# A change to a kernel

A Trainium2 kernel in raw Bass. Each change is traced through the code before it is run; then its result is given, and at the end why.

## The inputs

The reference program's inputs, by name, type and shape:

~~~text
L0_attn_a_x: float32 [4, 512, 256]
L0_attn_a_log_decay: float32 [16]
L0_attn_a_Wq: float32 [256, 256]
L0_attn_a_Wk: float32 [256, 256]
L0_attn_a_Wv: float32 [256, 256]
L0_attn_a_Wo: float32 [256, 256]
L0_attn_a_Wg1: float32 [256, 16]
L0_attn_a_Wg2: float32 [16, 256]
L0_attn_a_norm_w: float32 [256]
L0_attn_b_Wq: float32 [256, 256]
L0_attn_b_Wk: float32 [256, 64]
L0_attn_b_Wv: float32 [256, 64]
L0_attn_b_Wout: float32 [256, 256]
L0_ffn_gate_weight: float32 [32, 256]
L0_ffn_gate_up_proj: float32 [32, 192, 256]
L0_ffn_down_proj: float32 [32, 256, 96]
~~~

## The kernel

This version passes the check below. Parts that the changes do not touch are left out, as marked.

~~~python
from contextlib import ExitStack, contextmanager
import concourse.bass as bass
import numpy as np
from concourse import mybir
F32 = mybir.dt.float32
F32R = mybir.dt.float32r
I32 = mybir.dt.int32
U32 = mybir.dt.uint32
ALU = mybir.AluOpType
ACT = mybir.ActivationFunctionType
AX = mybir.AxisListType
P = 128
B, N, D = 4, 512, 256
# ... lines 14 to 16 left out
H, HD = 16, 16
# ... lines 18 to 33 left out
RESULTS = 22
LATER = 11
RESULTS_AT = PARTS_AT - RESULTS * 2 * D * 4
TILES = NT * RANKS + E
# ... lines 38 to 45 left out
    def sem(name):
        given.append(nc.alloc_semaphore(name))
        return given[-1]
# ... lines 49 to 56 left out
class Placer:
    def __init__(self, area, use):
        self.area, self.use, self.at = area, use, area.start
    def take(self, name, shape, dt):
        size = int(np.prod(shape[1:])) * 4
        v = self.area.nc.alloc_sbuf_tensor_at(f"{self.use}_{name}", shape, dt, offset=self.at)
        self.at += (size + 31) // 32 * 32
        assert self.at <= self.area.end
# ... lines 65 to 70 left out
    def __init__(self, eng, sem, base=0):
        self.eng, self.sem, self.base, self.n = eng, sem, base, 0
# ... lines 73 to 84 left out
    for i, (s, m, sp, mp) in enumerate(pairs):
# ... lines 86 to 89 left out
def lightning(nc, X, ident, ps, d, routing, xs_dram, tables_loaded, first_loads, x_loaded):
    HH = H // KD
    QUADS = H // 4
    UNITS = QUADS * TT
# ... lines 94 to 97 left out
    FINAL = 2 * QUADS + 2
    BY_ACT = 40
    with ExitStack() as ctx:
# ... lines 101 to 103 left out
        def sem(n):
            return signal(f"a_{n}")
# ... lines 106 to 168 left out
        y_ready, y_added = sem("y_ready"), sem("y_added")
        bank_front, banks_route, bank_y, bank_turned = 0, [ps[:, 1, :]] * 4, 2, 3
# ... lines 171 to 194 left out
        def scatters_at(unit):
            for f in range(B - 1):
                at = 2 * (unit - (f + 1) * UNITS - FINAL - routing.PLACED)
                if 0 <= at < routing.ALL:
                    yield f, at
                    yield f, at + 1
# ... lines 201 to 203 left out
        def front_of(s, g):
            if isinstance(g, int) and g == 0:
                return ps[:, (bank_front, bank_y, bank_turned)[(s - 1) % 3], :]
# ... lines 207 to 211 left out
        def split_loaded(eng, loads, loaded):
            eng.wait_ge(loaded, 16 * len(loads))
            for w, raw, _ in loads:
                nc.scalar.copy(w.hi[:, :, :], raw[:, :, :]).then_inc(w_hi_done, 1)
# ... lines 216 to 232 left out
        def _(pe):
# ... lines 234 to 322 left out
            def finish(n, q, b):
                c = TT * b + n
                if q == 1 and exists(c - 3):
# ... lines 326 to 328 left out
                    product(nc, ps[:, bank_y, D:2 * D], [og_t[:, k, :] for k in range(KD)],
                            [w_o[:, k, :] for k in range(KD)], True, True).then_inc(y_ready, 1)
# ... lines 331 to 338 left out
                if q == 3 and exists(c - 2):
# ... lines 340 to 342 left out
                    for k in range(KD):
                        ins = nc.tensor.transpose(ps[:, bank_y, k * P:(k + 1) * P],
# ... lines 345 to 377 left out
        def _(act):
            def project(s, g, h):
                front, cols = front_of(s, g), slice(h * W, (h + 1) * W)
                if s == 1:
                    act.wait_ge(norm.turned, KD * (g + 1))
                    nc.scalar.copy(xt.hi[:, :, :],
# ... lines 384 to 392 left out
                if s == 4:
                    act.wait_ge(g1_ready, g + 1)
                    nc.scalar.copy(g1[:, :], front[:, 0:W]).then_inc(g1_sb, 1)
# ... lines 396 to 407 left out
            def finish(n, q, b):
                c = TT * b + n
                if q == 0 and exists(c - 1):
# ... lines 411 to 413 left out
                    nc.scalar.copy(o_t[:, (n - 1) % 2, :], ps[:, bank_o, :]).then_inc(o_sb, 1)
                if q == 3 and exists(c - 2):
                    act.wait_ge(og_turned, c - 1)
                    if some(c - 2):
                        act.wait_ge(y_ready, c - 2)
                    nc.scalar.copy(og_t.hi[:, :, :],
                                   ps[:, bank_y, 0:D].rearrange("p (k n) -> p k n", k=KD)).then_inc(og_hi, 1)
# ... lines 421 to 518 left out
        def _(dve):
# ... lines 520 to 569 left out
            def finish(n, q, b):
                c = TT * b + n
                if q == 0 and exists(c - 3):
                    dve.wait_ge(og_hi, c - 2)
                    nc.vector.tensor_tensor(og_t.lo[:, :, :], ps[:, bank_y, 0:D].rearrange("p (k n) -> p k n", k=KD),
                                            og_t.hi[:, :, :].bitcast(F32), ALU.subtract).then_inc(og_lo, 1)
                if q == 2 and exists(c - 3):
                    dve.wait_ge(y_ready, c - 2)
                    x = X[:, bass.ds(c - 3, 1), :]
                    nc.vector.tensor_tensor(x, x, ps[:, bank_y, D:2 * D][:, None, :], ALU.add).then_inc(y_added, 1)
# ... lines 580 to 652 left out
class Norm:
# ... lines 654 to 656 left out
        def sem(n):
            return signal(f"{name}_{n}")
# ... lines 659 to 701 left out
    def high(self, eng, f, k, xt, bank):
        eng.wait_ge(self.turned, KD * f + k + 1)
        self.nc.scalar.copy(xt.hi[:, k, :], bank[:, 0:self.tiles * P]).then_inc(self.hi_ready, 1)
# ... lines 705 to 724 left out
class Routing:
    STEPS = 15
    PLACED = 13
# ... lines 728 to 732 left out
        def sem(n):
            return signal(f"{name}_{n}")
# ... lines 735 to 764 left out
        self.before = sb("before", [P, TT + 1, E])
# ... lines 766 to 822 left out
        nc, ps = self.nc, banks
# ... lines 824 to 851 left out
    def scalar(self, act, step, f, banks):
        nc = self.nc
        if step in (4, 5):
            k = step - 4
            act.wait_ge(self.turned, KD * f + k + 1)
            nc.scalar.copy(self.xt[:, k, :], banks[k]).then_inc(self.xt_ready, 1)
# ... lines 858 to 980 left out
        for n, (after, tiles) in enumerate(PHASES):
# ... lines 982 to 1060 left out
            steps.settle()
            steps(nc.vector.tensor_reduce(self.row[:, :], both(self.own), AX.X, ALU.add))
            steps(nc.vector.tensor_tensor(self.valid[:, :], self.valid[:, :], tables.shift[:, :], ALU.mult))
            steps.settle()
            steps(nc.vector.tensor_tensor(self.row[:, :], self.row[:, :], self.valid[:, :], ALU.add))
            if final:
                steps(nc.vector.tensor_scalar(self.pads[:, :], self.count[:, 0, :], -1.0, None, ALU.add))
            else:
                steps(nc.vector.tensor_scalar(flat(self.used), flat(self.since), -1.0, float(tiles), ALU.mult, ALU.add))
                steps.settle()
                steps(nc.vector.tensor_tensor(flat(self.used), flat(self.used), flat(self.avail), ALU.min))
                steps.settle()
                for q in range(Q):
                    steps(nc.vector.scalar_tensor_tensor(out=self.done_tiles[:, :], in0=self.used[:, q, :], scalar=0.0,
                                                         in1=self.done_tiles[:, :], op0=ALU.max, op1=ALU.add))
                    steps.settle()
            steps.settle()
            steps(nc.vector.tensor_copy(self.tab[:, n, 0:2], self.eid[:, :]))
            nc.vector.tensor_tensor(self.tab[:, n, 2:4], self.row[:, :], tables.dummy[:, :], ALU.add).then_inc(self.listed, 1)
        self.lst_n = steps.n
    def wait_tiles(self, eng, n):
        eng.wait_ge(self.listed, n + 1)
class Results:
    RING = 2
    FOLDS = RANKS.bit_length()
    def __init__(self, nc, sem, X, ys, slots, parts, y_dram):
        self.nc, self.X, self.ys, self.slots, self.parts, self.y_dram = nc, X, ys, slots, parts, y_dram
        self.scattered = [sem(f"scattered{i}") for i in range(RESULTS)]
        self.loaded = [sem(f"loaded{i}") for i in range(self.RING)]
        self.folded, self.added = sem("folded"), sem("added")
    def at(self, u):
        return (u - TILES // 2) % RESULTS
    def wait_free(self, eng, u):
        if u >= RESULTS:
            eng.wait_ge(self.scattered[self.at(u)], 32 * (u // RESULTS))
    def wait_scattered(self, eng, pairs):
        for u in range(max(0, pairs - RESULTS), pairs):
            eng.wait_ge(self.scattered[self.at(u)], 32 * (u // RESULTS + 1))
    def scatter(self, pool, u):
        i = self.at(u)
        for j in range(2):
            self.nc.gpsimd.indirect_dma_start(
                self.y_dram, bass.IndirectOffsetOnAxis(self.slots[:, i, j:j + 1].bitcast(U32), 0), self.ys[:, i, j, :],
                None, bounds_check=NT * P * RANKS - 1, oob_is_err=False).then_inc(self.scattered[i], 16)
    def load(self, sp, t):
        if t >= self.RING:
            sp.wait_ge(self.added, t - self.RING + 1)
        rows = self.y_dram[t * P * RANKS:(t + 1) * P * RANKS, :].rearrange("(p r) n -> p r n", r=RANKS)
        sp.dma_start(self.parts[:, t % self.RING, :, :], rows).then_inc(self.loaded[t % self.RING], 16)
    def add(self, dve, t):
        dve.wait_ge(self.loaded[t % self.RING], 16 * (t // self.RING + 1))
        parts, left = self.parts[:, t % self.RING, :, :], RANKS
        for fold in range(self.FOLDS):
            pairs, left = left // 2, (left + 1) // 2
            self.nc.vector.tensor_tensor(parts[:, 0:pairs, :], parts[:, 0:pairs, :], parts[:, left:left + pairs, :],
                                         ALU.add).then_inc(self.folded, 1)
            dve.wait_ge(self.folded, self.FOLDS * t + fold + 1)
        self.nc.vector.tensor_tensor(self.X[:, t, :], self.X[:, t, :], parts[:, 0, :], ALU.add).then_inc(self.added, 1)
def experts(nc, ident, ps, name, routing, w_gu, w_d, xs_dram, results, steps_at, scatters_at, results_at, loads_at,
            adds_at, out_rows, wait_weights):
    RING = 8
    PAIRS = TILES // 2
    LAST = len(PHASES) - 1
    GU = 2 * INTER
    FLUSH = 4
    PADS_AT = 18
    PADS = 4
    LOADED = [COVERED[sum(t >= n for n in (2 * TT, 3 * TT, 3 * TT + TT // 2))] // 2 for t in range(NT)]
    with ExitStack() as ctx:
        signal = ctx.enter_context(signals(nc))
        def sb(n, shape, dt=F32):
            return ctx.enter_context(nc.sbuf_tensor(f"{name}_{n}", shape, dt))
        def sem(n):
            return signal(f"{name}_{n}")
        xs = sb("xs", [P, RING, 2, ROW])
        xts = sb("xts", [P, 2, 2 * KD * P])
        gate = sb("gate", [P, 2, 2, INTER])
        h = sb("h", [P, 2, 2, P])
        hts = sb("hts", [P, 2, 2 * P])
        loaded = [sem(f"loaded{i}") for i in range(RING)]
# ... lines 1141 to 1146 stand in the diff
        starts = [sum(tiles for _, tiles in PHASES[:n]) // 2 for n in range(len(PHASES))]
        assert nc.sbuf_base <= RESULTS_AT
        block = ctx.enter_context(nc.Block())
        def place(u):
            n = max(n for n, start in enumerate(starts) if start <= u)
            return n, u - starts[n]
        def from_list(eng, engine, u, first, most):
            n, at = place(u)
            if at == 0:
                routing.wait_tiles(eng, n)
            return nc.values_load_multi_w_load_instructions(
                routing.tab[at:at + 1, n, first:first + 2], engines=[engine], min_val=0, max_val=most,
                skip_runtime_bounds_check_because="the list is clipped to the experts and their rows")[1]
        def experts_of(eng, engine, u):
            return from_list(eng, engine, u, 0, E - 1)
        def rows_of(sp, u):
            return from_list(sp, mybir.EngineType.SP, u, 2, STORED - P)
        @block.sync
        def _(sp):
            def load(u):
                n, at = place(u)
                if at == 0:
                    for f in range(PHASES[n][0] + 1):
                        sp.wait_ge(routing.scattered[f], 16 * routing.ALL)
                    if n == LAST:
# ... lines 1172 to 1177 stand in the diff
                if first == 0:
                    routing.wait_tiles(sp, LAST)
                for e in range(first, first + count):
                    row = nc.values_load(routing.pads[0:1, e:e + 1], engines=[mybir.EngineType.SP], min_val=0,
                                         max_val=DUMMY - P,
                                         skip_runtime_bounds_check_because="an expert has at most every token")
                    sp.dma_start(xs_dram[bass.ds(row, P), :],
                                 routing.tables.pad_rows[:, :]).then_inc(pads_stored, 16)
            def load_results(t):
                if t == 0 or LOADED[t] > LOADED[t - 1]:
                    results.wait_scattered(sp, LOADED[t])
                results.load(sp, t)
                if out_rows is not None and t >= results.RING:
                    store(t - results.RING)
            def store(t):
                sp.wait_ge(results.added, t + 1)
                sp.dma_start(out_rows[:, t, :], results.X[:, t, :]).then_inc(out_stored, 16)
            wait_weights(sp)
            for u in range(PAIRS + 6 * TT):
                if u < PAIRS:
                    load(u)
                if PADS_AT <= u < PADS_AT + E // PADS:
                    store_pads(PADS * (u - PADS_AT), PADS)
                for t in loads_at(u):
                    load_results(t)
            if out_rows is not None:
                for t in range(NT - results.RING, NT):
                    store(t)
                sp.wait_ge(out_stored, 16 * NT)
        @block.tensor
        def _(pe):
            def turn(u):
                pe.wait_ge(loaded[u % RING], 32 * (u // RING + 1))
                if u >= 2:
                    pe.wait_ge(xt_sb, u - 1)
                for j in range(2):
                    for k in range(KD):
                        o = (KD * j + k) * P
                        ins = nc.tensor.transpose(ps[:, bank_x[u % 2], o:o + P], xs[:, u % RING, j, k * P:(k + 1) * P],
                                                  ident[:, :])
                ins.then_inc(turned, 1)
            def gate_up(u):
                experts = experts_of(pe, mybir.EngineType.PE, u)
                pe.wait_ge(xt_sb, u + 1)
                if u >= 2:
                    pe.wait_ge(h_ready, u - 1)
                for j in range(2):
                    for k in range(KD):
                        o = (KD * j + k) * P
                        ins = nc.tensor.matmul(ps[:, bank_gu[u % 2], j * GU:(j + 1) * GU], xts[:, u % 2, o:o + P],
                                               w_gu[:, k, bass.ds(experts[j] * GU, GU)], start=(k == 0),
                                               stop=(k == KD - 1))
                ins.then_inc(gu_ready, 1)
                return experts
            def turn_hidden(u):
                pe.wait_ge(h_ready, u + 1)
                if u >= 1:
                    pe.wait_ge(ht_sb, u)
                for j in range(2):
                    ins = nc.tensor.transpose(ps[:, bank_h, j * P:(j + 1) * P], h[:, u % 2, j, :], ident[:, :])
                ins.then_inc(h_turned, 1)
            def down(u, experts):
# ... lines 1240 to 1245 stand in the diff
                ins.then_inc(down_ready, 1)
            held = {}
            wait_weights(pe)
            for u in range(PAIRS + FLUSH):
                if u < PAIRS:
                    turn(u)
                if 0 <= u - 1 < PAIRS:
                    held[u - 1] = gate_up(u - 1)
                if 0 <= u - 2 < PAIRS:
                    turn_hidden(u - 2)
                if 0 <= u - 3 < PAIRS:
                    down(u - 3, held.pop(u - 3))
                for step, f in steps_at(u):
                    routing.tensor(pe, step, f, bank_route)
        @block.scalar
        def _(act):
            def keep_x(u):
                act.wait_ge(turned, u + 1)
                if u >= 2:
                    act.wait_ge(gu_ready, u - 1)
                nc.scalar.copy(xts[:, u % 2, :], ps[:, bank_x[u % 2], :]).then_inc(xt_sb, 1)
            def silu(u):
                act.wait_ge(gu_ready, u + 1)
                if u >= 2:
                    act.wait_ge(h_ready, u - 1)
                src = ps[:, bank_gu[u % 2], 0:2 * GU].rearrange("p (j n) -> p j n", j=2)[:, :, 0:INTER]
                nc.scalar.activation(gate[:, u % 2, :, :], src, ACT.Silu).then_inc(silu_done, 1)
            def keep_hidden(u):
                act.wait_ge(h_turned, u + 1)
                if u >= 2:
                    act.wait_ge(down_ready, u - 1)
                nc.scalar.copy(hts[:, u % 2, :], ps[:, bank_h, 0:2 * P]).then_inc(ht_sb, 1)
# ... lines 1278 to 1285 stand in the diff
                if 0 <= u - 1 < PAIRS:
                    silu(u - 1)
                if 0 <= u - 4 < PAIRS:
                    keep_result(u - 4)
                if 0 <= u - 2 < PAIRS:
                    keep_hidden(u - 2)
                for step, f in steps_at(u):
                    routing.scalar(act, step, f, bank_route)
        @block.vector
        def _(dve):
            def gated(u):
                experts = experts_of(dve, mybir.EngineType.DVE, u)
                dve.wait_ge(loaded[u % RING], 32 * (u // RING + 1))
                results.wait_free(dve, u)
                i = results.at(u)
                for j in range(2):
                    nc.vector.tensor_copy(results.slots[:, i, j:j + 1], xs[:, u % RING, j, bass.ds(experts[j] + D + E, 1)])
                dve.wait_ge(silu_done, u + 1)
                if u >= 2:
                    dve.wait_ge(h_turned, u - 1)
                else:
                    dve.wait_ge(h_zero, 1)
                for j in range(2):
                    share = xs[:, u % RING, j, bass.ds(experts[j] + D, 1)]
                    up = ps[:, bank_gu[u % 2], j * GU + INTER:(j + 1) * GU]
# ... lines 1311 to 1318 stand in the diff
                    routing.vector(dve, step, f, bank_route)
                for t in adds_at(u):
                    results.add(dve, t)
        @block.gpsimd
        def _(pool):
            for u in range(PAIRS + FLUSH):
                for step, f in steps_at(u):
                    routing.gpsimd(pool, step, f)
                for f, k in scatters_at(u):
# ... lines 1328 to 1333 stand in the diff
def attention(nc, X, ident, ps, d, area, turned_area, routing, xs_dram, results, load_down):
    PAIRS = H // 2
    SRC = 4 * HD
    GROUP = TT * 2
    UNITS = KV * GROUP
    ROT = D + KV * HD
    HEADS = H + KV
    STEPS = UNITS // 2
    RING = 4
    LATE = 5
    TURNS = 26
    AFTER = (1, 3, 4)
    with ExitStack() as ctx:
        signal = ctx.enter_context(signals(nc))
        def sb(n, shape, dt=F32):
            return ctx.enter_context(nc.sbuf_tensor(f"b_{n}", shape, dt))
        def sem(n):
            return signal(f"b_{n}")
        w_qkv, w_qkv_raw = loaded_parts(nc, ctx, "b_w_qkv", [P, KD * QKV])
        wqkv = Parts(*(w.rearrange("p (k n) -> p k n", k=KD) for w in (w_qkv.hi[:, :], w_qkv.lo[:, :])))
        w_out, w_out_raw = loaded_parts(nc, ctx, "b_w_out", [P, KD, D])
        cos = sb("cos", [P, TT, HD])
        sin = sb("sin", [P, TT, HD])
        ahead = Placer(area, "b")
        xt = Parts(sb("xt_hi", [P, KD, N], F32R), sb("xt_lo", [P, KD, N], F32R))
        work = ahead.take("work", [P, TT * H * SRC], F32)
        raw = ahead.take("raw", [P, TT, QKV], F32)
        k_stack = ahead.take("k_stack", [P, TT * KV, 2 * SRC], F32)
        v_pad = sb("v_pad", [P, TT, KV, PAD])
        ssq = sb("ssq", [P, 2, TT])
        mean_sq = sb("mean_sq", [P, 2, TT])
        rrms = sb("rrms", [P, 2, TT])
        root = sb("root", [P, 2, TT])
        xn = work[:, 0:TT * D].rearrange("p (t n) -> p t n", t=TT)
        norm = Norm(nc, sb, signal, "ln", xn)
        q_t = sb("q_t", [P, PAIRS, N], F32R)
        k_t = sb("k_t", [P, KV, N], F32R)
        assert nc.sbuf_base <= RESULTS_AT + (RESULTS - LATER) * 2 * D * 4
        probs = sb("probs", [P, RING, 2, N])
        enc = sb("enc", [P, N])
        rsum = sb("rsum", [P, TT, G])
        heads = sb("heads", [P, TT, D])
        in_turn = Placer(turned_area, "b_turned")
        heads_t = Parts(in_turn.take("hi", [P, KD, 2 * P], F32R), in_turn.take("lo", [P, KD, 2 * P], F32R))
        assert nc.sbuf_base <= PARTS_AT
        term1 = work[:, 0:TT * ROT].rearrange("p (t n) -> p t n", t=TT)
        term2 = work[:, TT * ROT:2 * TT * ROT].rearrange("p (t n) -> p t n", t=TT)
        squares = work[:, 2 * TT * ROT:3 * TT * ROT].rearrange("p (t n) -> p t n", t=TT)
        q_stack = work[:, :].rearrange("p (r c) -> p r c", c=SRC)
        vec, const_loaded, zeroed, root_set = sem("vec"), sem("const_loaded"), sem("zeroed"), sem("root_set")
        qkv_ready, qkv_sb, squares_done = sem("qkv_ready"), sem("qkv_sb"), sem("squares_done")
        mean_ready, rrms_ready, rotated = sem("mean_ready"), sem("rrms_ready"), sem("rotated")
        q_hi, k_hi, q_stacked, k_stacked = sem("q_hi"), sem("k_hi"), sem("q_stacked"), sem("k_stacked")
        q_turned, k_turned, q_parts, k_parts = sem("q_turned"), sem("k_turned"), sem("q_parts"), sem("k_parts")
        v_copied = sem("v_copied")
        logits_ready, exp_done, values_done = sem("logits_ready"), sem("exp_done"), sem("values_done")
        enc_sb, enc_turned, rsum_ready, head_ready = (sem("enc_sb"), sem("enc_turned"), sem("rsum_ready"),
                                                      sem("head_ready"))
        heads_turned, heads_hi, heads_lo = sem("heads_turned"), sem("heads_hi"), sem("heads_lo")
        y_ready, y_added = sem("y_ready"), sem("y_added")
        w_loaded, w_hi_done, w_lo_done = sem("w_loaded"), sem("w_hi_done"), sem("w_lo_done")
        VEC = norm.steps + 6 * TT
        FINISH = 10
        bank_values, bank_out = 6, 7
        banks_route = [ps[:, 4, :], ps[:, 5, :], ps[:, 4, :], ps[:, 7, :]]
        ROUTE = {10: 0, 11: 1, 12: 2, 16: 4, 17: 5, 18: 6, 20: 7, 22: 8, 24: 9, 26: 10, 29: 11, 30: 12, 31: 13}
        ROUTE_LAST = {10: 0, 11: 1, 12: 2, 13: 4, 14: 5, 15: 6, 16: 7, 17: 8, 18: 9, 19: 10, 21: 11, 22: 12, 23: 13, 24: 14}
        LATE_PAIRS = range(TILES // 2 - LATER, TILES // 2)
        block = ctx.enter_context(nc.Block())
        consts = [(w_out_raw[:, :, :].rearrange("p k n -> p (k n)"), d["Wout"]),
                  (cos[:, :, :].rearrange("p t n -> p (t n)"), d["cos"]),
                  (sin[:, :, :].rearrange("p t n -> p (t n)"), d["sin"])]
        raw_q = raw[:, :, 0:D]
        raw_k = raw[:, :, D:ROT]
        q_rows = q_stack.rearrange("p (t h) c -> p t h c", t=TT)
        k_rows = k_stack[:, :, :].rearrange("p (t g) (r s e) -> p t g r s e", t=TT, r=4, s=2)
        def by_head(v):
            return v.rearrange("p t (h e) -> p t h e", e=HD)
        def first(b):
            return isinstance(b, int) and b == 0
# ... lines 1414 to 1429 left out
        def slots_of(spans, slot):
            at = 0
            for begin, end, each in spans:
                if begin <= slot < end:
                    return range(at + (slot - begin) * each, at + (slot - begin + 1) * each)
                at += (end - begin) * each
# ... lines 1436 to 1457 left out
        def _(sp):
# ... lines 1459 to 1461 left out
            for t in range(TT, NT):
                if t == 3 * TT:
                    results.wait_scattered(sp, TILES // 2)
                results.load(sp, t)
            sp.wait_ge(q_turned, PAIRS * B)
# ... lines 1467 to 1470 left out
        def _(pe):
            def prepare(slot, f):
                if slot == 6:
                    if not first(f):
                        pe.wait_ge(q_parts, PAIRS * f)
# ... lines 1476 to 1489 left out
            def turn(f, i):
# ... lines 1491 to 1496 left out
                elif turn_bank(f, i) == turn_bank(f, i - 1):
                    pe.wait_ge(q_parts, PAIRS * f + i)
# ... lines 1499 to 1511 left out
            def logits(u, b):
                g, st, jp = u // GROUP, u // 2 % TT, u % 2
                if u % GROUP == 0:
                    pe.wait_ge(q_parts, PAIRS * b + 2 * g + 2)
# ... lines 1516 to 1526 left out
            def values(i, b):
# ... lines 1528 to 1533 left out
                for j in range(G):
                    ins = nc.tensor.matmul(ps[j * PAD:(j + 1) * PAD, bank_values, :], v_pad[:, st, g, :],
                                           probs[:, (2 * i + j // 2) % RING, j % 2, :], start=(st == 0),
# ... lines 1537 to 1562 left out
            def project(y, b):
# ... lines 1564 to 1570 left out
                ins.then_inc(y_ready, 1)
# ... lines 1572 to 1582 left out
            def body(b, more):
                for u in range(UNITS):
                    logits(u, b)
                    if u >= RING - 1 and u % 2 == 1:
# ... lines 1587 to 1597 left out
                    for step, f in steps_at(u, b):
                        if step == 4:
                            pe.wait_ge(qkv_sb, TT * min(b + 2, B))
                            pe.wait_ge(q_parts, PAIRS * (b + 1))
# ... lines 1602 to 1612 left out
        def _(act):
            def prepare(slot, f):
# ... lines 1615 to 1617 left out
                if 10 <= slot < 10 + TT:
# ... lines 1619 to 1622 left out
                    nc.scalar.copy(raw[:, t, :], ps[:, 4 + t % 2, 0:QKV]).then_inc(qkv_sb, 1)
                if slot == 21:
                    act.wait_ge(rotated, f + 1)
                    nc.scalar.copy(q_rows[:, :, :, 0:HD].bitcast(F32R), by_head(raw_q)).then_inc(q_hi, 1)
                if slot == 22:
                    nc.scalar.copy(q_rows[:, :, :, HD:2 * HD].bitcast(F32R), by_head(raw_q)).then_inc(q_hi, 1)
                if slot == 23:
                    for r in range(4):
                        nc.scalar.copy(k_rows[:, :, :, r, 0, :].bitcast(F32R), by_head(raw_k)).then_inc(k_hi, 1)
                if TURNS < slot <= TURNS + LATE:
                    q_out(f, slot - TURNS - 1)
            def q_out(f, i):
                act.wait_ge(q_turned, PAIRS * f + i + 1)
                nc.scalar.copy(q_t[:, i, :], ps[:, turn_bank(f, i), :]).then_inc(q_parts, 1)
            def finish(slot, b):
                if slot in (5, 8):
                    y = 0 if slot == 5 else 1
                    act.wait_ge(heads_turned, 2 * b + y + 1)
                    if y == 1:
                        act.wait_ge(y_ready, 2 * b + 1)
                    nc.scalar.copy(heads_t.hi[:, :, :],
                                   heads_bank(y, b).rearrange("p (k n) -> p k n", k=KD)).then_inc(heads_hi, 1)
            def body(b, more):
                for u in range(UNITS):
# ... lines 1647 to 1653 left out
                    if u == 0 and first(b):
                        results.wait_scattered(act, TILES // 2)
                    if u >= RING or not first(b):
                        act.wait_ge(values_done, STEPS * b + u // 2 - 1)
                    nc.scalar.activation(probs[:, u % RING, :, :], ps[:, 2 * (u % 2):2 * (u % 2) + 2, :], ACT.Exp,
# ... lines 1659 to 1662 left out
            nc.scalar.copy(w_qkv.hi[:, :], w_qkv_raw[:, :]).then_inc(w_hi_done, 1)
# ... lines 1664 to 1666 left out
            nc.scalar.copy(w_out.hi[:, :, :], w_out_raw[:, :, :]).then_inc(w_hi_done, 1)
# ... lines 1668 to 1671 left out
        def _(pool):
# ... lines 1673 to 1684 left out
            def body(b, more):
                for u in range(UNITS):
# ... lines 1687 to 1690 left out
                    for v in results_at(u, b):
                        results.scatter(pool, v)
# ... lines 1693 to 1702 left out
            for slot in range(UNITS):
                prepare(slot, 0)
                for v in results_at(slot, -1):
                    results.scatter(pool, v)
            batches(body)
        @block.vector
        def _(dve):
# ... lines 1710 to 1726 left out
            def prepare(slot, f, done):
                steps = Steps(dve, vec, f * VEC)
                steps.n = done
                if slot == 0:
                    dve.wait_ge(results.added, TT * (f + 1))
                    norm.statistics(dve, steps, f, x_of(f))
                if slot == 5:
                    if not first(f):
                        dve.wait_ge(q_turned, PAIRS * f)
# ... lines 1736 to 1799 left out
            def add_out(y, b):
                dve.wait_ge(y_ready, 2 * b + y + 1)
# ... lines 1802 to 1819 left out
            def body(b, more):
                done = 0
                for u in range(UNITS):
# ... lines 1823 to 1838 left out
                    for t in adds_at(u, b):
                        results.add(dve, t)
            done = 0
            routing.set_constants()
            for slot in range(UNITS):
                for t in adds_at(slot, -1):
                    results.add(dve, t)
# ... lines 1846 to 1858 left out
def program(nc, d, out):
    x_rows = d["x"].rearrange("b (t p) n -> p (b t) n", p=P)
    out_rows = out.rearrange("b (t p) n -> p (b t) n", p=P)
    with ExitStack() as ctx:
# ... lines 1863 to 1865 left out
        X = sb("X", [P, NT, D])
        ident = sb("ident", [P, P])
        ps = ctx.enter_context(nc.psum_tensor("ps", [P, 8, N], F32))
# ... lines 1869 to 1879 left out
        y_dram = nc.dram_tensor("result_rows", (NT * P * RANKS, D), F32, kind="Internal").ap()
        slots = sb("result_slots", [P, RESULTS, 2], I32)
        ys = nc.alloc_sbuf_tensor_at("ys", [P, RESULTS, 2, D], F32, offset=RESULTS_AT)
        parts = nc.alloc_sbuf_tensor_at("parts", [P, Results.RING, RANKS, D], F32, offset=PARTS_AT)
# ... lines 1884 to 1911 left out
        def scatters_at(u, scattered):
# ... lines 1913 to 1916 left out
            at = 2 * (u - Routing.PLACED)
            if left <= u and 0 <= at < Routing.ALL:
                yield B - 1, at
                yield B - 1, at + 1
# ... lines 1921 to 1929 left out
        def sums_at(u, last):
            first, count = (62, NT) if last else (66, TT)
            at = u - first
            if at >= 0 and at % 2 == 0 and at // 2 < count:
                yield at // 2
# ... lines 1935 to 1940 left out
        for use in ("f", "g"):
            with signals(nc) as of_routing, ExitStack() as held:
# ... lines 1943 to 1946 left out
                results = Results(nc, lambda n: signal(f"{use}_result_{n}"), X, ys, slots, parts, y_dram)
# ... lines 1948 to 1954 left out
                experts(nc, ident, ps, use, routing, w_gu, w_d[use], xs_dram, results, steps_at,
# ... lines 1956 to 1958 left out
                held_results = results
# ... lines 1960 to 1965 left out
def constants():
# ... lines 1967 to 1971 left out
    c["ahead"] = np.broadcast_to((i + 1).astype(f), (P, P)).copy()
    c["left"] = (P - 1 - i).astype(f)[:, None].copy()
# ... lines 1974 to 1977 left out
    c["first_row"] = np.broadcast_to((np.arange(E) * ROOM + 1).astype(f), (P, E)).copy()
# ... lines 1979 to 1982 left out
    c["expert"] = np.broadcast_to(np.tile(np.arange(E), CLASSES).astype(f), (P, CLASSES * E)).copy()
# ... lines 1984 to 2013 left out
def kernel(**inputs):
# ... lines 2015 to 2023 left out
    return r.results[0]["out_0"]
~~~

## The check

Each version is built for the chip and then run in the instruction-level simulator with its race detector on. The run must end, and the outputs must be finite and agree with the reference within bounds. A version can fail by a data race, a semaphore race, a deadlock, NaN or inf, wrong values, a read of memory that it has not written, or a refusal by the build. The simulator fills memory that was never written with NaN and refuses most reads of bytes that still belong to an earlier tile.

## Change 1, to the kernel above

~~~diff
--- before.py
+++ after.py
@@ -1141,6 +1141,7 @@
         turned, xt_sb, gu_ready, silu_done = sem("turned"), sem("xt_sb"), sem("gu_ready"), sem("silu_done")
         h_zero, h_ready, h_turned, ht_sb = sem("h_zero"), sem("h_ready"), sem("h_turned"), sem("ht_sb")
         down_ready, y_ready, pads_stored = sem("down_ready"), sem("y_ready"), sem("pads_stored")
+        y_second = sem("y_second")
         out_stored = sem("out_stored")
         bank_x, bank_gu, bank_h, bank_y = (0, 2), (3, 4), 5, (6, 7)
         bank_route = [ps[:, 1, :]] * 4
@@ -1172,6 +1173,7 @@
                         sp.wait_ge(pads_stored, 16 * E)
                 if u >= RING:
                     sp.wait_ge(y_ready, u - RING + 1)
+                    sp.wait_ge(y_second, u - RING + 1)
                 for j, row in enumerate(rows_of(sp, u)):
                     sp.dma_start(xs[:, u % RING, j, :], xs_dram[bass.ds(row, P), :]).then_inc(loaded[u % RING], 16)
             def store_pads(first, count):
@@ -1240,6 +1242,7 @@
                 pe.wait_ge(ht_sb, u + 1)
                 if u >= 2:
                     pe.wait_ge(y_ready, u - 1)
+                    pe.wait_ge(y_second, u - 1)
                 for j in range(2):
                     ins = nc.tensor.matmul(ps[:, bank_y[u % 2], j * D:(j + 1) * D], hts[:, u % 2, j * P:(j + 1) * P],
                                            w_d[:, bass.ds(experts[j] * D, D)], start=True, stop=True)
@@ -1278,8 +1281,7 @@
             def keep_result(u):
                 act.wait_ge(down_ready, u + 1)
                 results.wait_free(act, u)
-                nc.scalar.copy(results.ys[:, results.at(u), :, :],
-                               ps[:, bank_y[u % 2], :].rearrange("p (j n) -> p j n", j=2)).then_inc(y_ready, 1)
+                nc.scalar.copy(results.ys[:, results.at(u), 0, :], ps[:, bank_y[u % 2], 0:D]).then_inc(y_ready, 1)
             for u in range(PAIRS + FLUSH):
                 if u < PAIRS:
                     keep_x(u)
@@ -1311,8 +1313,14 @@
                     ins = nc.vector.scalar_tensor_tensor(out=h[:, u % 2, j, 0:INTER], in0=up, scalar=share,
                                                          in1=gate[:, u % 2, j, :], op0=ALU.mult, op1=ALU.mult)
                 ins.then_inc(h_ready, 1)
+            def second_result(u):
+                dve.wait_ge(down_ready, u + 1)
+                nc.vector.tensor_copy(results.ys[:, results.at(u), 1, :],
+                                      ps[:, bank_y[u % 2], D:2 * D]).then_inc(y_second, 1)
             nc.vector.memset(h[:, :, :, INTER:], 0.0).then_inc(h_zero, 1)
             for u in range(PAIRS + 6 * TT):
+                if 0 <= u - 4 < PAIRS:
+                    second_result(u - 4)
                 if 0 <= u - 1 < PAIRS:
                     gated(u - 1)
                 for step, f in steps_at(u):
@@ -1328,6 +1336,7 @@
                     routing.scatter(pool, f, k, xs_dram)
                 for v in results_at(u):
                     pool.wait_ge(y_ready, v + 1)
+                    pool.wait_ge(y_second, v + 1)
                     results.scatter(pool, v)
             if out_rows is None:
                 results.wait_scattered(pool, PAIRS - LATER)
~~~

### Trace

1. The diff, hunk by hunk.
 - Hunk 1 adds the semaphore `y_second`.
 - Hunk 2 (SP `load`) adds a wait on `y_second` at `u - RING + 1` before an `xs` slot is refilled.
 - Hunk 3 (PE `down`) adds `y_second >= u - 1` before PSUM bank 6 or 7 is overwritten.
 - Hunk 4 (ACT `keep_result`) now copies only columns 0:D of the bank into `ys[..., 0, :]`.
 - Hunk 5 (DVE) adds `second_result`, which copies columns D:2D of the same bank into `ys[..., 1, :]` and increments `y_second`. It is called for `u - 4` at the head of each trip.
 - Hunk 6 (pool) adds a wait on `y_second` before `results.scatter`.

2. Are shapes and operands legal? `D` is 256, so a bank row of 512 fp32 splits into 0:256 and 256:512. Both sources are [128, 256] fp32 and both destinations are [128, 256] fp32 slices of `ys`. ACT and DVE may both read PSUM and write SBUF. Between them the two copies write the whole pair slot that the single old copy wrote. No buffer grows, and the one new semaphore is created by `sem(...)` like its neighbours.

3. Is `y_second` counted correctly? DVE runs `for u in range(PAIRS + 6 * TT)` with `TT` = 512/128 = 4, so 24 trailing trips exist and `0 <= u - 4 < PAIRS` covers every pair. Pair 0 brings the count to 1 at trip 4, pair 1 to 2 at trip 5, and pair PAIRS-1 to PAIRS at trip PAIRS+3. One engine increments it, in queue order. Pool's `v + 1`, PE's `u - 1` (pair u-2, same bank parity) and SP's `u - RING + 1` (pair u-8, same `xs` slot) each name the right pair. The counts hold.

4. Can DVE, now waiting for `down_ready` before `gated`, close a cycle? At DVE trip 10, `second_result(6)` needs `down_ready >= 7`, from PE trip 9. `down(6)` there needs `ht_sb >= 7`, which is ACT `keep_hidden(6)` at trip 8, and that needs `turn_hidden(6)` at PE trip 8. The latter needs `h_ready >= 7`, from `gated(6)` at DVE trip 7. Before `down(6)`, PE trip 9 also runs `turn_hidden(7)`, needing `gated(7)` at DVE trip 8. The new wait in `down(6)` is `y_second >= 5`, pair 4, issued at DVE trip 8. All of these precede trip 10.
   At trip 4, `second_result(0)` needs PE trip 3, which uses `gated(1)` from DVE trip 2. In the last case, trip PAIRS+3 needs PE trip PAIRS+2, inside PE's range of PAIRS+4. SP loading pair 8 needs `y_second >= 1`, from trip 4, while `gated(8)` is only at trip 9. These chains show no cycle.

5. Does `second_result` overwrite a `ys` half that a scatter still reads? It has no `wait_free` of its own. `gated(u)` runs `results.wait_free(dve, u)`, three trips earlier on the same DVE queue. For pair 22 that is `scattered[...] >= 32`, both scatters of pair 0 into the same slot. That wait has been passed before trip 26 issues the copy, so this reuse closes. On the other side, pool waits for both `y_ready` and `y_second` before scattering, so both halves are written and complete. The scatter of `j = 1` reads no stale bytes.

6. Does PE overwrite a bank while DVE still reads it? `down(2)` goes to bank 6 and now needs `y_ready >= 1` and `y_second >= 1`. Both readers of pair 0 have then finished, so the PE-to-reader direction is ordered.

7. Are the two readers of one bank ordered against each other? ACT does `act.wait_ge(down_ready, u + 1)`, then `results.wait_free(act, u)`, then reads `ps[:, bank_y[u % 2], 0:D]`. DVE does `dve.wait_ge(down_ready, u + 1)` and reads `ps[:, bank_y[u % 2], D:2 * D]`. For pair 0, both start from `down_ready` = 1 and both read bank 6 on partitions 0 to 127. ACT does not wait on `y_second`; DVE does not wait on `y_ready`.

8. Could an indirect chain order them? At trip 4 ACT has run `silu(3)` before `keep_result(0)`, which needs only `gu_ready >= 4` and `h_ready >= 2`. The latter is `gated(1)`, at DVE trip 2 and before `second_result(0)`. In the other direction, DVE before `second_result(0)` has waited in `gated(2)` on `silu_done >= 3`, which ACT issues at trip 3, before `keep_result(0)`. Neither wait lies after one read and before the other. For a middle pair, 10, the same offsets apply: ACT `silu(13)` needs `h_ready >= 12` (`gated(11)`, DVE trip 12), while `second_result(10)` is at DVE trip 14. The last pair has only its common `down_ready` wait. `wait_free` concerns pair u-22 and orders nothing between the readers.

9. Do disjoint columns rescue the pair? The Trainium skill's page on PSUM says that two engines on one bank and quadrant at once raise a collision, ScalarE read against VectorE read included, disjoint columns too, and that the readers mostly get wrong data. Each copy covers all four quadrants, so quadrants do not separate them. Before the change, ACT alone read `bank_y` here. The other shared bank in this block, `bank_gu`, is read by ACT in `silu` and then by DVE only after `dve.wait_ge(silu_done, u + 1)`, so that access is ordered.

10. Weighing: shapes, counts, slot reuse, PE overwrite and progress all close. What remains is an unordered pair of reads of banks 6 and 7 by ACT and DVE, released by the same increment on every pair. The doubt is whether the detector reports read against read in a bank; if it does not, nothing else found here would fail. The forecast is a PSUM bank conflict, reported as a data race at an early pair.

Verdict before the run: it fails with a data race (chance of passing: 29 in 100).

### Result

The version failed with a data race.

~~~text
PsumBankConflict: PSUM bank conflict (core 0): Activation READ(ps) and the earlier DVE READ(ps) both use PSUM bank 6, partitions 0-31, and nothing orders them: the earlier instruction is DVE instruction #607 and engine Activation is only synchronized with DVE instructions through #598.
Prior Instruction I-10575 : DVE TensorCopy wait:S[f_down_ready]>=1 out=[dt.float32@ys_52_set+8448:[[11264, 128], [1, 256]]] in=[dt.float32@ps_set+3328:[[4096, 128], [1, 256]]]  update:S[f_y_second]++1
Current Instruction I-9631 : ACT TensorCopy wait:S[f_down_ready]>=1 out=[dt.float32@ys_52_set+8192:[[11264, 128], [1, 256]]] in=[dt.float32@ps_set+3072:[[4096, 128], [1, 256]]]  update:S[f_y_ready]++1
~~~

## Trying a fix

Step 7 found this fault. ACT's `keep_result(0)` read and the earlier DVE `second_result(0)` read, instruction #607, share PSUM bank 6. Both wait only for `f_down_ready` >= 1, and Activation's knowledge of DVE ends at #598. The repair must order the two reads of each pair or split them by banks or quadrants.

~~~diff
--- before.py
+++ after.py
@@ -1316,4 +1316,5 @@
             def second_result(u):
                 dve.wait_ge(down_ready, u + 1)
+                dve.wait_ge(y_ready, u + 1)
                 nc.vector.tensor_copy(results.ys[:, results.at(u), 1, :],
                                       ps[:, bank_y[u % 2], D:2 * D]).then_inc(y_second, 1)
~~~

`y_ready` at u + 1 rises when ACT's read of pair u completes, so DVE reads the bank afterwards; `down(u + 2)` still waits for both. The risk is a cycle. ACT issues `keep_result(u - 4)` directly after `silu(u - 1)`, which `gated(u - 1)` needs in the same DVE trip anyway, and `down(u - 4)` was already awaited. Only the trailing trips and the left-out routing steps leave doubt, besides a fault hidden behind the first. Chance of passing: 88 in 100.

The patched version passed the check.

The run confirms that waiting for `y_ready` at u + 1 orders the two reads and that no cycle or hidden fault shows under the check; the patched version was not run on a chip. The patch cures the fault: the collision demands some order or a split by banks or quadrants. It gives up the overlap of the two reads of one pair, while reads of different pairs in banks 6 and 7 may still overlap. The printed code shows no other place to mend.

## Why change 1 failed

The deciding rule is on the Trainium skill's PSUM page, and the check enforces it: two engines in one bank × 32-partition quadrant at once collide, read against read and disjoint columns included. Before the change, ACT alone read the result bank, and `down` waited for that one reader through `y_ready`.

A chip would be harmed if the reads overlap: the page measured a hardware error and mostly wrong data for colliding readers. This kernel on a chip: not run.

The trace in hindsight. The forecast was right. Steps 7 to 9 decided it, and they hold: both reads are released by `down_ready`, no chain comes between them, and disjoint columns do not help. Pair 0 on bank 6, which step 7 named, is the pair in the message.

The result settles the doubt in step 10: the detector does report read against read in one bank. The patched version keeps `second_result` ahead of `gated` and without a `wait_free` of its own, and it passed, which agrees with steps 4 and 5 under the check.

Steps 4, 8 and 9 rest in part on left-out lines: `steps_at` and most of the routing code run in the same trips. `bank_route` (bank 1) is handed to both `routing.scalar` and `routing.vector`, so step 9 does not show that `bank_gu` is the only other shared bank.

To carry over. When a copy out of PSUM is split between ACT and DVE, check that the two reads lie in different banks or quadrants, or that one waits for the other; disjoint columns of one bank and a shared wait on the producer do not order them.
